# A change to a kernel

A Trainium2 kernel in raw Bass. Each change is traced through the code before it is run; then its result is given, and at the end why.

## The inputs

From the reference program:

~~~python
kernel_name = 'mk_adaln_attn_ffn_d1_seqx_r4_14e385'
~~~

The reference program's inputs, by name, type and shape:

~~~text
x: float32 [4, 512, 512]
fside_BxSxS_0: float32 [4, 512, 512]
cond_512: float32 [4, 128]
L0_cond_w: float32 [512]
L0_cond_u: float32 [512]
L0_attn_w_qkv: float32 [1536, 512]
L0_attn_w_o: float32 [512, 512]
L0_cond2_w: float32 [512]
L0_cond2_u: float32 [512]
L0_ffn_w_gate: float32 [2048, 512]
L0_ffn_w_up: float32 [2048, 512]
L0_ffn_w_down: float32 [512, 2048]
~~~

## The kernel

This version passes the check below. Parts that the changes do not touch are left out, as marked.

~~~python
import math
from contextlib import ExitStack
import concourse.bass as bass
from concourse import mybir
P = 128
ALU = mybir.AluOpType
ACT = mybir.ActivationFunctionType
AX_X = mybir.AxisListType.X
F32 = mybir.dt.float32
F32R = mybir.dt.float32r
BF16 = mybir.dt.bfloat16
FP8 = mybir.dt.float8e4
I32 = mybir.dt.int32
U16 = mybir.dt.uint16
EXP_CAP = 30.0
DEN_FLOOR = 1e-8
MASKED = -1e30
EXPONENT = 0x7F800000
BLOCK = 32
CAPPED_EXP = math.exp(EXP_CAP)
SMALLEST, LARGEST = 2.0 ** -120, 2.0 ** 120
E2M3_MAX, E2M1_MAX = 7.5, 6.0
ROUND_1_BIT = 1.5 * 2.0 ** 22
class Chain:
    def __init__(self, eng, sem, per_turn, turn):
        self.eng, self.sem, self.per_turn, self.turn, self.n = eng, sem, per_turn, turn, 0
    def link(self, ins):
        self.n += 1
        ins.then_inc(self.sem, 1)
        self.eng.wait_ge(self.sem, self.turn * self.per_turn + self.n)
def adaln_attention_ffn(nc, x, fside, cond, w1, u1, w2, u2, w_qkv, w_o, w_gate, w_up, w_down, out):
    B, _, CJ, T = x.shape
    C = CJ * P
    HD = 32
    GROUPS = C // P
    HG = P // HD
    TT = T // P
    F = w_gate.shape[2]
    FJ = F // P
    FC = FJ // 4
    WC = F // 512
    CAUSAL = [T - P * k for k in range(TT)]
    P_AT = [sum(CAUSAL[:k]) for k in range(TT)]
    P_LEN = sum(CAUSAL)
    UNITS = HG * TT
    SCALE = HD ** -0.5
    nc.disable_value_cache = True
    with ExitStack() as ctx:
        def sb(name, shape, dt):
            return ctx.enter_context(nc.sbuf_tensor(name, shape, dt))
        def sem(name):
            return ctx.enter_context(nc.semaphore(name))
        wqkv = sb("wqkv", [P, CJ, 3 * C], F32)
        wo = sb("wo", [P, GROUPS, C], F32)
        gate_q = sb("gate_q", [P, CJ, F], BF16)
        up_q = sb("up_q", [P, CJ, F], BF16)
        down_q = sb("down_q", [P, FJ, C], BF16)
        ident = sb("ident", [P, P], F32)
        identb = sb("identb", [P, P], BF16)
        hide_kq = sb("hide_kq", [P, P], BF16)
        hide_qk = sb("hide_qk", [P, P], BF16)
        ones = sb("ones", [P, HD], F32)
        pick = sb("pick", [P, HG, P], BF16)
        pickf = sb("pickf", [P, HG], F32)
        tf = sb("tf", [P, B], F32)
        tf2 = sb("tf2", [P, B], F32)
# ... lines 67 to 91 left out
        negmax = sb("negmax", [P, 2, TT, HG], F32)
        maxrow = sb("maxrow", [P, 2, T], BF16)
        HT = HG * T
        region_at = (nc.sbuf_base + 31) // 32 * 32
        region = sb("region", [P, 4 * HT + HG * P_LEN], F32)
        def cut(at, n, dt, pattern=None, **sizes):
            v = region[:, at:at + n]
            v = v if dt == F32 else v.bitcast(dt)
            return v.rearrange(pattern, **sizes) if pattern else v
        stacks = nc.alloc_sbuf_tensor_at("stacks", [P, 4, HG, T], F32R, offset=region_at)
        at_stack = [2, 0]
        qs, ks = [stacks[:, a] for a in at_stack], [stacks[:, a + 1] for a in at_stack]
        probs = cut(4 * HT, HG * P_LEN, F32, "p (i t) -> p i t", i=HG)
# ... lines 105 to 121 left out
        bank = [ctx.enter_context(nc.psum_tensor(f"bank{i}", [P, 512], F32)) for i in range(8)]
# ... lines 123 to 154 left out
        qk_low = sem("qk_low")
        stacked = [[sem(f"stacked{s}_{i}") for i in range(HG)] for s in range(2)]
        s_ready = sem("s_ready")
        max_taken = sem("max_taken")
        mt_ready = sem("mt_ready")
        mt_high = sem("mt_high")
        mt_low = sem("mt_low")
        st_ready = sem("st_ready")
        p_ready = sem("p_ready")
        pv_ready = sem("pv_ready")
# ... lines 165 to 169 left out
        xq_ready = sem("xq_ready")
        gu_ready = sem("gu_ready")
        silu_ready = sem("silu_ready")
        inter_ready = sem("inter_ready")
        iq_ready = sem("iq_ready")
        down_ready = sem("down_ready")
        out_ready = sem("out_ready")
        stored = sem("stored")
        WU = 4 * B
        block = ctx.enter_context(nc.Block())
        def landing(n):
            return inter[:, 4 * (n % 4):4 * (n % 4) + 4, :]
        def qk_banks(g):
            return (bank[6:8], bank[4:6], bank[0:2], bank[0:2])[g]
        def unit(b, u):
            return u // CJ % 2 == 0, u % CJ, CJ + b * (2 * CJ) + u
        def fside_tile(b, u):
            return fside[b if type(u) is int and u < CJ else b + 1, :, u % CJ, :]
        @block.sync
        def _(sp):
            sp.sem_inc(out_ready, 1)
            sp.sem_inc(down_ready, 1)
            for t, d in ((condb, cond), (wu[:, 0, :], w1), (wu[:, 1, :], w2), (wu[:, 2, :], u1), (wu[:, 3, :], u2)):
                sp.dma_start(t, d).then_inc(small_in, 16)
            for j in range(2):
                sp.dma_start(kt[:, j, :], fside[0, :, j, :]).then_inc(k_in[j], 16)
            sp.dma_start(h[:, :, :], x[0]).then_inc(h_in, 16)
            sources = [(w, c) for w in (w_gate, w_up) for c in range(WC)]
            for n, (w, c) in enumerate(sources):
                if n >= 4:
                    sp.wait_ge(quartered, n - 3)
                sp.dma_start(landing(n), w[:, :, 512 * c:512 * c + 512]).then_inc(chunk_in[n % 4], 16)
                if n == 3:
                    sp.dma_start(wqkv[:, :, :], w_qkv).then_inc(weights_in, 16)
                    sp.dma_start(wo[:, :, :], w_o).then_inc(weights_in, 16)
                    sp.dma_start(xt[:, :, :], x[0]).then_inc(x_in, 16)
            for c in range(FC):
                n = 2 * WC + c
                sp.wait_ge(quartered, n - 3)
                sp.dma_start(landing(n), w_down[:, 4 * c:4 * c + 4, :]).then_inc(chunk_in[n % 4], 16)
            def stack(b, g):
                s, at = g % 2, at_stack[g % 2]
                sp.wait_ge(qk_low, b * (2 * GROUPS) + 2 * g + 2)
                for i in range(HG):
                    if g >= 2:
                        sp.wait_ge(st_ready, b * (GROUPS * UNITS) + (g - 2) * UNITS + TT * (i + 1))
                    rows = slice(HD * i, HD * i + HD)
                    for r, (q, k) in enumerate(((0, 2), (0, 3), (1, 2), (1, 3))):
                        sp.dma_start(stacks[HD * r:HD * r + HD, at:at + 2, i, :].bitcast(F32),
                                     halves[rows, q:k + 1:k - q, :].bitcast(F32)).then_inc(stacked[s][i], 16)
            def turn(b, more):
                sp.wait_ge(down_ready, 1 + b)
                stack(b, 1)
                for g in range(2, GROUPS):
                    if g == GROUPS - 1 and more:
                        sp.wait_ge(qk_ready, b * (2 * GROUPS) + 2 * GROUPS)
                        sp.dma_start(h[:, :, :], x[b + 1]).then_inc(h_in, 16)
                    stack(b, g)
                if more:
                    sp.wait_ge(iq_ready, b * FC + FC)
                    stack(b + 1, 0)
                for j in range(CJ):
                    sp.wait_ge(out_ready, 1 + b * CJ + j + 1)
                    sp.dma_start(out[b, :, j, :], xt[:, j, :]).then_inc(stored, 16)
                sp.wait_ge(stored, b * (16 * CJ) + 16 * CJ)
                if more:
                    sp.dma_start(xt[:, :, :], x[b + 1]).then_inc(x_in, 16)
            sp.wait_ge(quartered, 2 * WC + 2)
            stack(0, 0)
            sp.wait_ge(quartered, 2 * WC + FC)
            with sp.Fori(0, B - 1) as b:
                turn(b, True)
            turn(B - 1, False)
            sp.wait_ge(weights_in, 32)
        @block.gpsimd
        def _(pool):
            nc.gpsimd.memset(ident[:, :], 0.0).then_inc(made, 1)
            nc.gpsimd.memset(hide_kq[:, :], 0.0).then_inc(made, 1)
            nc.gpsimd.memset(hide_qk[:, :], 0.0).then_inc(made, 1)
            nc.gpsimd.memset(pickf[:, :], 0.0).then_inc(made, 1)
            nc.gpsimd.memset(ones[:, :], 1.0).then_inc(made, 1)
            nc.gpsimd.memset(maxrow[:, :, :], 0.0).then_inc(made, 1)
            pool.wait_ge(made, 6)
            nc.gpsimd.affine_select(out=ident[:, :], in_=ident[:, :], compare_op=ALU.not_equal, fill=1.0,
                                    base=0, pattern=[[-1, P]], channel_multiplier=1).then_inc(made, 1)
            nc.gpsimd.affine_select(out=hide_kq[:, :], in_=hide_kq[:, :], compare_op=ALU.is_ge, fill=MASKED,
                                    base=0, pattern=[[1, P]], channel_multiplier=-1).then_inc(made, 1)
            nc.gpsimd.affine_select(out=hide_qk[:, :], in_=hide_qk[:, :], compare_op=ALU.is_ge, fill=MASKED,
                                    base=0, pattern=[[-1, P]], channel_multiplier=1).then_inc(made, 1)
            nc.gpsimd.affine_select(out=pickf[:, :], in_=pickf[:, :], compare_op=ALU.not_equal, fill=1.0,
                                    base=0, pattern=[[-1, HG]], channel_multiplier=1).then_inc(made, 1)
            pool.wait_ge(made, 10)
            nc.gpsimd.affine_select(out=pickf[:, :], in_=pickf[:, :], compare_op=ALU.not_equal, fill=1.0,
                                    base=-HD, pattern=[[-1, HG]], channel_multiplier=1).then_inc(made, 1)
        @block.scalar
        def _(act):
            def table(n):
                nc.scalar.add_instruction(mybir.InstLoadActFuncSet(name=nc.get_next_instruction_name(), act_func_set_id=n))
            def cap_exp(b, u):
                act.wait_ge(capped, unit(b, u)[2] + 1)
                nc.scalar.activation(ek[:, :], ek[:, :], ACT.Exp).then_inc(ek_ready, 1)
            def weigh(b, u):
                second, j, U = unit(b, u)
                act.wait_ge(k_in[u % 2], (CJ // 2) * 16 + b * (16 * CJ) + 16 * (u // 2) + 16)
                if not (type(U) is int and U == 0):
                    act.wait_ge(summed, U)
                nc.scalar.activation(eu[:, :], kt[:, u % 2, :], ACT.Exp,
                                     bias=wu[:, 2 + second, j:j + 1]).then_inc(eu_ready, 1)
                for f, tile in enumerate((fd, fn)):
                    act.wait_ge(fwd_ready, 2 * U + f + 1)
                    nc.scalar.activation(tile[:, :], tile[:, :], ACT.Copy,
                                         scale=omd2[:, CJ * second + j:CJ * second + j + 1]).then_inc(weighted, 1)
            def reciprocals(b, u, last=2 * CJ):
                U = unit(b, u)[2]
                act.wait_ge(den_ready, U + 1)
                nc.scalar.activation(rec[:, :], den[:, :], ACT.Ln).then_inc(rec_ready, 1)
                act.wait_ge(rec_ready, 2 * U + 1)
                nc.scalar.activation(rec[:, :], rec[:, :], ACT.Exp, scale=-1.0).then_inc(rec_ready, 1)
                if u + 2 < last:
                    act.dma_start(kt[:, u % 2, :], fside_tile(b, u + 2)).then_inc(k_in[u % 2], 16)
            table(6)
            act.wait_ge(small_in, 80)
            nc.scalar.activation(ew[:, :, :], wu[:, 0:2, :], ACT.Exp).then_inc(exp_w, 1)
            act.wait_ge(exp_w, 1)
            nc.scalar.activation(ew[:, :, :], ew[:, :, :], ACT.Exp, scale=-1.0).then_inc(exp_w, 1)
            act.wait_ge(setup, 1)
            nc.scalar.activation(tf[:, :], tf[:, :], ACT.Exp, scale=-1.0).then_inc(exp_w, 1)
            table(0)
            act.wait_ge(h_in, 16)
            nc.scalar.activation(h[:, :, :], h[:, :, :], ACT.Tanh, scale=0.5).then_inc(tanh_ready, 1)
            table(6)
            def halve(n):
                act.wait_ge(chunk_in[n % 4], 16 * (n // 4) + 16)
                high = landing(n).bitcast(U16).rearrange("... (t h) -> ... t h", h=2)[..., 1]
                nc.scalar.activation((q16, q16_2)[n % 2].bitcast(U16), high, ACT.Copy).then_inc(halved, 1)
            cap_exp(-1, CJ)
            halve(0)
# ... lines 307 to 321 left out
            def copy_values(b, first, last):
                for t in range(first, last):
                    act.wait_ge(v_ready, b * TT + t + 1)
                    nc.scalar.activation(v_sb[:, t, :], bank[4 + t % 2][:, :], ACT.Copy).then_inc(v_copied, 1)
            def high_parts(b, g):
                qk_bank = qk_banks(g)
                for s in range(2):
                    act.wait_ge(qk_ready, b * (2 * GROUPS) + 2 * g + s + 1)
                    if s == 0 and not (g == 0 and type(b) is int and b == 0):
                        for head in stacked[(g - 1) % 2]:
                            act.wait_ge(head, b * (STACK_INC * GROUPS // 2) + STACK_INC * ((g + 1) // 2))
                    nc.scalar.activation(halves[:, 2 * s, :], qk_bank[s][:, :], ACT.Copy).then_inc(qk_high, 1)
            def max_high(b, g):
                act.wait_ge(mt_ready, b * GROUPS + g + 1)
                if g >= 2:
                    act.wait_ge(st_ready, b * (GROUPS * UNITS) + (g - 1) * UNITS)
                nc.scalar.activation(maxrow[0:HG, g % 2, :], bank[2][0:HG, :], ACT.Copy).then_inc(mt_high, 1)
            def exps(b, g, first, last):
                for n in range(first, last):
                    i, t = n // TT, n % TT
                    act.wait_ge(st_ready, b * (GROUPS * UNITS) + g * UNITS + n + 1)
                    nc.scalar.activation(probs[:, i, P_AT[t]:P_AT[t] + CAUSAL[t]],
                                         bank[4 + n % 2][:, 0:CAUSAL[t]], ACT.Exp,
                                         scale=SCALE).then_inc(p_ready, 1)
            def sum_reciprocal(b, g):
                act.wait_ge(pv_ready, b * GROUPS + g + 1)
                nc.scalar.activation(rsum[:, :], bank[7][:, :], ACT.Ln).then_inc(rsum_ready, 1)
                act.wait_ge(rsum_ready, b * (2 * GROUPS) + 2 * g + 1)
                nc.scalar.activation(rsum[:, :], rsum[:, :], ACT.Exp, scale=-1.0).then_inc(rsum_ready, 1)
            def turn(b, more):
                last = 2 * CJ + 2 if more else CJ
                scans = 2 * CJ if more else CJ
                weigh(b, 0)
                high_parts(b, 1)
                cap_exp(b, 1)
                reciprocals(b, 0, last)
                weigh(b, 1)
                max_high(b, 0)
                cap_exp(b, 2)
                for g in range(GROUPS):
                    u = 2 * g + 1
                    if g:
                        act.wait_ge(pv_ready, b * GROUPS + g)
                    exps(b, g, 0, 4)
                    if g:
                        sum_reciprocal(b, g - 1)
                    exps(b, g, 4, 6)
                    if g < 2:
                        high_parts(b, g + 2)
                    exps(b, g, 6, 10)
                    if u < scans:
                        reciprocals(b, u, last)
                    exps(b, g, 10, 12)
                    if u + 1 < scans:
                        weigh(b, u + 1)
                    exps(b, g, 12, 14)
                    if u + 2 < scans:
                        cap_exp(b, u + 2)
                    exps(b, g, 14, 16)
                    if g + 1 < GROUPS:
                        max_high(b, g + 1)
                    if u + 1 == CJ and more:
                        table(0)
                        act.wait_ge(h_in, b * 16 + 32)
                        nc.scalar.activation(h[:, :, :], h[:, :, :], ACT.Tanh, scale=0.5).then_inc(tanh_ready, 1)
                        table(6)
                    if u + 1 < scans:
                        reciprocals(b, u + 1, last)
                        weigh(b, u + 2)
                    if u + 3 < scans or (u + 3 == scans + 2 and more):
                        cap_exp(b, u + 3 if u + 3 < scans else scans)
                sum_reciprocal(b, GROUPS - 1)
                if more:
                    copy_values(b + 1, 0, 2)
                table(18)
                for j in range(CJ):
                    act.wait_ge(x2_ready, b * CJ + j + 1)
                    nc.scalar.activation(tanh2[:, j, :], xt[:, j, :], ACT.Tanh, scale=0.5).then_inc(tanh2_ready, 1)
                if more:
                    copy_values(b + 1, 2, TT)
                    high_parts(b + 1, 0)
                for f in range(FJ):
                    act.wait_ge(gu_ready, b * FJ + f + 1)
                    if f >= 2:
                        act.wait_ge(inter_ready, b * FJ + f - 1)
                    nc.scalar.activation(silu[:, f % 2, :], bank[2 * (f % 4)][:, :], ACT.Silu).then_inc(silu_ready, 1)
                if more:
                    table(6)
            copy_values(0, 0, TT)
            high_parts(0, 0)
            with act.Fori(0, B - 1) as b:
                turn(b, True)
            table(6)
            turn(B - 1, False)
        def over(t, n=4):
            return t.rearrange("p (o t) -> p o t", o=1).to_broadcast([P, n, T])
        def carry():
            nc.vector.memset(carrier[:, :], 0.0)
        def exponents(ch, src, dst):
            high = src.bitcast(U16).rearrange("... (t h) -> ... t h", h=2)[..., 1]
            ch.link(nc.vector.tensor_scalar(dst.bitcast(U16), high, 0x7F80, None, ALU.bitwise_and))
        def spread_top(ch, groups):
            step = 1
            while step < groups:
                carry()
                ch.link(nc.vector.stream_shuffle(moved_e.bitcast(F32), top_e.bitcast(F32), [r ^ step for r in range(32)]))
                ch.link(nc.vector.tensor_tensor(top_e, top_e, moved_e, ALU.max))
                step *= 2
        def magnitude(ch, tile, first):
            exponents(ch, tile, top_e if first else tile_e)
            if not first:
                ch.link(nc.vector.tensor_tensor(top_e, top_e, tile_e, ALU.max))
        def act_scales(ch, groups):
            spread_top(ch, groups)
            ch.link(nc.vector.tensor_scalar(top_e, top_e, SMALLEST, LARGEST, ALU.max, ALU.min))
            nc.vector.tensor_scalar(scale_b[:, :], top_e, 16.0, None, ALU.mult)
            ch.link(nc.vector.tensor_scalar(inv.bitcast(U16), top_e.bitcast(U16), -1.0, float(250 << 7), ALU.mult, ALU.add))
        def round_acts(ch, src, dst):
            carry()
            ch.link(nc.vector.tensor_tensor(q8, src, over(inv), ALU.mult, saturate=False))
            carry()
            ch.link(nc.vector.tensor_scalar(q16, q8, E2M3_MAX / 64, -E2M3_MAX / 64, ALU.min, ALU.max))
            return nc.vector.tensor_tensor(dst, q16, over(scale_b), ALU.mult)
        class Lane:
            def __init__(self, dve, sem, q16, pair_e, top_e, moved_e, scale, top, bottom):
                self.dve, self.sem, self.n = dve, sem, 0
                self.q16, self.pair_e, self.top_e, self.moved_e = q16, pair_e, top_e, moved_e
                self.scale, self.top, self.bottom = scale, top, bottom
            def after(self):
                self.dve.wait_ge(self.sem, self.n)
            def step(self, ins):
                self.n += 1
                ins.then_inc(self.sem, 1)
        def top_exponents(lanes, copies):
            for i, l in enumerate(lanes):
                l.dve.wait_ge(halved, copies + i + 1)
                l.step(nc.vector.tensor_scalar(l.q16.bitcast(U16), l.q16.bitcast(U16), 0x7F80, None, ALU.bitwise_and))
            for l in lanes:
                l.after()
                nc.vector.tensor_tensor(l.pair_e, l.q16[:, 0:2, :], l.q16[:, 2:4, :], ALU.max).then_inc(topped, 1)
            for i, l in enumerate(lanes):
                l.dve.wait_ge(topped, copies + i + 1)
                l.step(nc.vector.tensor_tensor(l.top_e, l.pair_e[:, 0, :], l.pair_e[:, 1, :], ALU.max))
# ... lines 465 to 479 left out
        def round_weights(lanes, srcs, dsts, before, of=None):
# ... lines 481 to 497 left out
        def _(dve):
# ... lines 499 to 515 left out
            def batch_constants(part, b, k):
                cols = slice(CJ * part, CJ * part + CJ)
                col = b if type(b) is int else None
                src = decay_all[:, b, cols] if col is not None else decay_all[:, bass.ds(b, 1), cols].rearrange("p o c -> p (o c)")
                g = gain_all[:, b, :] if col is not None else gain_all[:, bass.ds(b, 1), :].rearrange("p o c -> p (o c)")
                nc.vector.tensor_copy(decay[:, cols], src)
                nc.vector.tensor_copy(gain[:, part:part + 1], g).then_inc(consts_set, 1)
                dve.wait_ge(consts_set, k + 1)
                nc.vector.tensor_tensor(omd2[:, cols], decay[:, cols], decay[:, cols], ALU.mult).then_inc(consts_set, 1)
                dve.wait_ge(consts_set, k + 2)
                nc.vector.tensor_scalar(omd2[:, cols], omd2[:, cols], -1.0, 1.0, ALU.mult, ALU.add).then_inc(consts_set, 1)
                dve.wait_ge(consts_set, k + 3)
            def cap(b, u):
                dve.wait_ge(k_in[u % 2], (CJ // 2) * 16 + b * (16 * CJ) + 16 * (u // 2) + 16)
                nc.vector.tensor_scalar(ek[:, :], kt[:, u % 2, :], EXP_CAP, None, ALU.min).then_inc(capped, 1)
            def forward(b, u):
                second, j, U = unit(b, u)
                d = decay[:, CJ * second + j:CJ * second + j + 1]
                dve.wait_ge(ek_ready, U + 1)
                if not (type(U) is int and U == 0):
                    dve.wait_ge(num_ready, U)
                nc.vector.tensor_tensor(ekv[:, :], ek[:, :], kt[:, u % 2, :], ALU.mult).then_inc(ekv_ready, 1)
                nc.vector.tensor_tensor_scan(fd[:, :], d.to_broadcast([P, T]), ek[:, :], 0.0, ALU.mult, ALU.add).then_inc(scanned, 1)
                dve.wait_ge(ekv_ready, U + 1)
                nc.vector.tensor_tensor_scan(fn[:, :], d.to_broadcast([P, T]), ekv[:, :], 0.0, ALU.mult, ALU.add).then_inc(scanned, 1)
                dve.wait_ge(scanned, 2 * U + 1)
                nc.vector.tensor_tensor(ends[:, 0:1], fd[:, T - 1:T], d, ALU.mult).then_inc(fwd_ready, 1)
                dve.wait_ge(scanned, 2 * U + 2)
                nc.vector.tensor_tensor(ends[:, 1:2], fn[:, T - 1:T], d, ALU.mult).then_inc(fwd_ready, 1)
            def backward(b, u):
                second, j, U = unit(b, u)
                d = decay[:, CJ * second + j:CJ * second + j + 1]
                if not (type(U) is int and U == 0):
                    dve.wait_ge(divided, U)
                    if u % (2 * CJ) != CJ:
                        dve.wait_ge(h_ready, b * CJ + CJ + min(u, 2 * CJ) - CJ if u > CJ else b * CJ + CJ)
                for f, (tile, dst) in enumerate(((fd, den), (fn, num))):
                    dve.wait_ge(weighted, 2 * U + f + 1)
                    dve.wait_ge(fwd_ready, 2 * U + f + 1)
                    nc.vector.tensor_tensor_scan(dst[:, ::-1], d.to_broadcast([P, T]), tile[:, ::-1],
                                                 ends[:, f:f + 1], ALU.mult, ALU.add).then_inc(bwd_ready, 1)
            def add_own(b, u):
                U = unit(b, u)[2]
                dve.wait_ge(eu_ready, U + 1)
                nc.vector.scalar_tensor_tensor(ekv[:, :], eu[:, :], CAPPED_EXP, kt[:, u % 2, :], ALU.min, ALU.mult).then_inc(euv_ready, 1)
                dve.wait_ge(bwd_ready, 2 * U + 1)
                nc.vector.scalar_tensor_tensor(den[:, :], eu[:, :], CAPPED_EXP, den[:, :], ALU.min, ALU.add).then_inc(summed, 1)
                dve.wait_ge(euv_ready, U + 1)
                dve.wait_ge(bwd_ready, 2 * U + 2)
                nc.vector.tensor_tensor(num[:, :], num[:, :], ekv[:, :], ALU.add).then_inc(num_ready, 1)
                dve.wait_ge(summed, U + 1)
                nc.vector.tensor_scalar(den[:, :], den[:, :], DEN_FLOOR, None, ALU.max).then_inc(den_ready, 1)
            def finish(b, u):
                second, j, U = unit(b, u)
                dve.wait_ge(rec_ready, 2 * U + 2)
                dve.wait_ge(den_ready, U + 1)
                nc.vector.tensor_tensor(den[:, :], den[:, :], rec[:, :], ALU.mult).then_inc(newton, 1)
                dve.wait_ge(num_ready, U + 1)
                nc.vector.scalar_tensor_tensor(num[:, :], num[:, :], gain[:, second:second + 1], rec[:, :], ALU.mult, ALU.mult).then_inc(newton, 1)
                dve.wait_ge(newton, 2 * U + 2)
                o = ratio2[:, j, :] if second else num[:, :]
                quotient = nc.vector.scalar_tensor_tensor(o, den[:, :], 2.0, num[:, :], ALU.subtract, ALU.mult)
                quotient.then_inc(divided, 1)
                if not second:
                    dve.wait_ge(tanh_ready, 1 + b + 1)
                    dve.wait_ge(divided, U + 1)
                    quotient = nc.vector.scalar_tensor_tensor(h[:, j, :], h[:, j, :], 1.0, num[:, :], ALU.add, ALU.mult)
                    quotient.then_inc(h_ready, 1)
# ... lines 584 to 611 left out
            for l, kept in ((a, inv), (c, c.bottom)):
                l.after()
                l.step(nc.vector.tensor_tensor(l.top_e, l.top_e, kept, ALU.max))
            a.after()
            c.after()
            a.step(nc.vector.tensor_tensor(a.top_e, a.top_e, c.top_e, ALU.max))
            spread_tops([a], BLOCK // FJ)
            round_weights(lanes, [landing(n + 2), landing(n + 3)], [down_q[:, 4 * i:4 * i + 4, :] for i in (2, 3)], n, a)
            for i, l in enumerate(lanes):
                dve.wait_ge(halved, n + 4 + i + 1)
                l.after()
                l.step(nc.vector.tensor_scalar(l.q16.bitcast(U16), l.q16.bitcast(U16), 0x7F80, None, ALU.bitwise_and))
            round_weights(lanes, [landing(n), landing(n + 1)], [down_q[:, 4 * i:4 * i + 4, :] for i in (0, 1)], n + 2, a)
            wq_done.extend(l.n for l in lanes)
            def low_parts(b, g):
                qk_bank = qk_banks(g)
                for s in range(2):
                    dve.wait_ge(qk_high, b * (2 * GROUPS) + 2 * g + s + 1)
                    nc.vector.tensor_tensor(halves[:, 2 * s + 1, :], qk_bank[s][:, :], halves[:, 2 * s, :].bitcast(F32),
                                            ALU.subtract).then_inc(qk_low, 1)
            def maxima(b, g, first, last):
                if g >= 2 and first == 0 and last:
                    dve.wait_ge(mt_ready, b * GROUPS + g - 1)
                for n in range(first, last):
                    i, t = n // TT, n % TT
                    dve.wait_ge(s_ready, b * (GROUPS * UNITS) + g * UNITS + n + 1)
                    nc.vector.tensor_reduce(negmax[:, g % 2, t, i:i + 1], bank[2 + n % 2][:, 0:P * (t + 1)], AX_X,
                                            ALU.max, negate=True).then_inc(max_taken, 1)
            def max_low(b, g):
                dve.wait_ge(mt_high, b * GROUPS + g + 1)
                nc.vector.tensor_tensor(maxrow[HD:HD + HG, g % 2, :], bank[2][0:HG, :], maxrow[0:HG, g % 2, :],
                                        ALU.subtract).then_inc(mt_low, 1)
            def normalise(b, g):
                G = b * GROUPS + g
                dve.wait_ge(rsum_ready, b * (2 * GROUPS) + 2 * g + 2)
                nc.vector.tensor_tensor(attn[:, g, :], bank[7][:, :], rsum[:, :], ALU.mult).then_inc(refined, 1)
                dve.wait_ge(refined, 2 * G + 1)
                nc.vector.scalar_tensor_tensor(rsum[:, :], attn[:, g, :], 2.0, rsum[:, :], ALU.subtract, ALU.mult).then_inc(refined, 1)
                dve.wait_ge(refined, 2 * G + 2)
                nc.vector.scalar_tensor_tensor(attn[:, g, :], bank[6][:, :], -1.0, rsum[:, :], ALU.mult, ALU.mult).then_inc(normed, 1)
            def turn(b, more):
                scans = 2 * CJ if more else CJ
                batch_constants(1, b, b * 6 + 3)
                maxima(b, 0, 0, 3)
                forward(b, 0)
                maxima(b, 0, 3, 6)
                low_parts(b, 1)
                cap(b, 1)
                maxima(b, 0, 6, 8)
                backward(b, 0)
                maxima(b, 0, 8, 11)
                add_own(b, 0)
                maxima(b, 0, 11, 14)
                forward(b, 1)
                maxima(b, 0, 14, 16)
                finish(b, 0)
                max_low(b, 0)
                cap(b, 2)
                for g in range(GROUPS):
                    u = 2 * g + 1
                    nxt = UNITS if g + 1 < GROUPS else 0
                    maxima(b, g + 1, 0, min(nxt, 3))
                    if u < scans:
                        backward(b, u)
                    maxima(b, g + 1, 3, min(nxt, 5))
                    if u < scans:
                        add_own(b, u)
                    maxima(b, g + 1, 5, min(nxt, 7))
                    if g < 2:
                        low_parts(b, g + 2)
                    maxima(b, g + 1, 7, min(nxt, 9))
                    if g:
                        normalise(b, g - 1)
                    if u + 1 == CJ and more:
                        batch_constants(0, b + 1, b * 6 + 6)
                    maxima(b, g + 1, 9, min(nxt, 11))
                    if u + 1 < scans:
                        forward(b, u + 1)
                    maxima(b, g + 1, 11, min(nxt, 13))
                    if u < scans:
                        finish(b, u)
                    if u + 2 < scans:
                        cap(b, u + 2)
                    maxima(b, g + 1, 13, min(nxt, 16))
                    if u + 1 < scans:
                        backward(b, u + 1)
                    if g + 1 < GROUPS:
                        max_low(b, g + 1)
                    if u + 1 < scans:
                        add_own(b, u + 1)
                        forward(b, u + 2)
                        finish(b, u + 1)
                    if u + 3 < scans or (u + 3 == scans + 2 and more):
                        cap(b, u + 3 if u + 3 < scans else scans)
                normalise(b, GROUPS - 1)
                qc = Chain(dve, quant, QUANT_STEPS, b)
                def join(j):
                    dve.wait_ge(tanh2_ready, b * CJ + j + 1)
                    dve.wait_ge(divided, CJ + b * (2 * CJ) + CJ)
                    qc.link(nc.vector.scalar_tensor_tensor(ratio2[:, j, :], tanh2[:, j, :], 1.0, ratio2[:, j, :], ALU.add, ALU.mult))
                    magnitude(qc, ratio2[:, j, :], j == 0)
                dve.wait_ge(x_in, b * 16 + 16)
                for j in range(CJ):
                    dve.wait_ge(proj_ready, b * CJ + j + 1)
                    nc.vector.tensor_tensor(xt[:, j, :], bank[j][:, :], xt[:, j, :], ALU.add).then_inc(x2_ready, 1)
                    if j:
                        join(j - 1)
# ... lines 719 to 723 left out
                for f in range(FJ):
                    dve.wait_ge(silu_ready, b * FJ + f + 1)
                    nc.vector.tensor_tensor(inter[:, f, :], bank[2 * (f % 4) + 1][:, :], silu[:, f % 2, :],
                                            ALU.mult).then_inc(inter_ready, 1)
                    dve.wait_ge(inter_ready, b * FJ + f + 1)
                    magnitude(qc, inter[:, f, :], f == 0)
                act_scales(qc, BLOCK // FJ)
                for c in range(FC):
                    round_acts(qc, inter[:, 4 * c:4 * c + 4, :], inter_q[:, 4 * c:4 * c + 4, :]).then_inc(iq_ready, 1)
                assert qc.n == QUANT_STEPS, qc.n
                for j in range(CJ):
                    dve.wait_ge(down_ready, b + 2)
                    nc.vector.tensor_tensor(xt[:, j, :], bank[j][:, :], xt[:, j, :], ALU.add).then_inc(out_ready, 1)
            low_parts(0, 0)
            with dve.Fori(0, B - 1) as b:
                turn(b, True)
            turn(B - 1, False)
        @block.tensor
        def _(pe):
            def project_values(b, first, last):
                pe.wait_ge(h_ready, b * CJ + CJ)
                for t in range(first, last):
                    if t >= 2:
                        pe.wait_ge(v_copied, b * TT + t - 1)
                    for j in range(CJ):
                        mm = nc.tensor.matmul(bank[4 + t % 2][:, :], h[:, j, P * t:P * t + P], wqkv[:, j, 2 * C:3 * C],
                                              start=(j == 0), stop=(j == CJ - 1))
                    mm.then_inc(v_ready, 1)
            def project_qk(b, g, s, first=0, last=CJ):
                if s == 0 and g == 3:
                    pe.wait_ge(qk_low, b * (2 * GROUPS) + 2 * g)
                for j in range(first, last):
                    mm = nc.tensor.matmul(qk_banks(g)[s][:, :], wqkv[:, j, C * s + P * g:C * s + P * g + P], h[:, j, :],
                                          start=(j == 0), stop=(j == CJ - 1))
                if last == CJ:
                    mm.then_inc(qk_ready, 1)
            def scores(b, g, n):
                s, i, t = g % 2, n // TT, n % TT
                if t == 0:
                    pe.wait_ge(stacked[s][i], b * (STACK_INC * GROUPS // 2) + STACK_INC * (g // 2 + 1))
                if g > 0 or n >= 2:
                    pe.wait_ge(max_taken, b * (GROUPS * UNITS) + g * UNITS + n - 1)
                o = bank[2 + n % 2]
                nc.tensor.matmul(o[:, 0:P * (t + 1)], qs[s][:, i, P * t:P * t + P], ks[s][:, i, 0:P * (t + 1)],
                                 start=True, stop=False)
                nc.tensor.matmul(o[:, P * t:P * t + P], identb[:, :], hide_qk[:, :],
                                 start=False, stop=True).then_inc(s_ready, 1)
            def transpose_maxima(b, g):
                pe.wait_ge(max_taken, b * (GROUPS * UNITS) + (g + 1) * UNITS)
                for t in range(TT):
                    mm = nc.tensor.transpose(bank[2][0:HG, P * t:P * t + P], negmax[:, g % 2, t, :], ident[:, :])
                mm.then_inc(mt_ready, 1)
            def scores_by_key(b, g, n):
                s, i, t = g % 2, n // TT, n % TT
                if n == 0:
                    pe.wait_ge(mt_low, b * GROUPS + g + 1)
                    if g == 0:
                        pe.wait_ge(qk_low, b * (2 * GROUPS) + 4)
                if g > 0 or n >= 2:
                    pe.wait_ge(p_ready, b * (GROUPS * UNITS) + g * UNITS + n - 1)
                o = bank[4 + n % 2][:, 0:CAUSAL[t]]
                nc.tensor.matmul(o, ks[s][:, i, P * t:P * t + P], qs[s][:, i, P * t:T], start=True, stop=False)
                nc.tensor.matmul(o, pick[:, i, :], maxrow[:, s, P * t:T], start=False, stop=False)
                nc.tensor.matmul(o[:, 0:P], identb[:, :], hide_kq[:, :], start=False, stop=True).then_inc(st_ready, 1)
            def weigh_values(b, g):
                if g >= 1:
                    pe.wait_ge(normed, b * GROUPS + g)
                pe.wait_ge(p_ready, b * (GROUPS * UNITS) + g * UNITS + UNITS)
                for t in range(TT):
                    for o, sums in ((bank[6], False), (bank[7], True)):
                        for i in range(HG):
                            w = ones[:, :] if sums else v_sb[:, t, (HG * g + i) * HD:(HG * g + i + 1) * HD]
                            mm = nc.tensor.matmul(o[HD * i:HD * i + HD, P * t:T], w,
                                                  probs[:, i, P_AT[t]:P_AT[t] + CAUSAL[t]],
                                                  start=(t == 0), stop=(t == TT - 1), tile_position=(0, HD * i))
                mm.then_inc(pv_ready, 1)
            def turn(b, more):
                pe.wait_ge(out_ready, 1 + b * CJ)
                for n in range(UNITS):
                    scores(b, 0, n)
                    if 3 <= n < 3 + 2 * CJ:
                        project_qk(b, 2, (n - 3) // CJ, (n - 3) % CJ, (n - 3) % CJ + 1)
                transpose_maxima(b, 0)
                for g in range(GROUPS):
                    for n in range(UNITS):
                        scores_by_key(b, g, n)
                        if g + 1 < GROUPS:
                            scores(b, g + 1, n)
                        if g == 1 and n in (2, 6):
                            project_qk(b, 3, n // 4)
                    if g + 1 < GROUPS:
                        transpose_maxima(b, g + 1)
                    weigh_values(b, g)
                if more:
                    project_values(b + 1, 0, 2)
                pe.wait_ge(normed, b * GROUPS + GROUPS)
                for j in range(CJ):
                    for g in range(GROUPS):
                        mm = nc.tensor.matmul(bank[j][:, :], wo[:, g, P * j:P * j + P], attn[:, g, :],
                                              start=(g == 0), stop=(g == GROUPS - 1))
                    mm.then_inc(proj_ready, 1)
                if more:
                    project_values(b + 1, 2, TT)
                    for s in range(2):
                        project_qk(b + 1, 0, s)
                for steps, done in zip(wq_steps, wq_done):
                    pe.wait_ge(steps, done)
                pe.wait_ge(xq_ready, b + 1)
                for f in range(FJ):
                    if f == 2 and more:
                        pe.wait_ge(v_copied, b * TT + 2 * TT)
                    if f == 3 and more:
                        pe.wait_ge(qk_low, b * (2 * GROUPS) + 2 * GROUPS + 2)
                    if f >= 4:
                        pe.wait_ge(inter_ready, b * FJ + f - 3)
                    for o, w in ((0, gate_q), (1, up_q)):
                        for j in range(CJ):
                            mm = nc.tensor.matmul(bank[2 * (f % 4) + o][:, :], w[:, j, P * f:P * f + P], xq[:, j, :],
                                                  start=(j == 0), stop=(j == CJ - 1))
                    mm.then_inc(gu_ready, 1)
                pe.wait_ge(inter_ready, b * FJ + FJ)
                if more:
                    for s in range(2):
                        project_qk(b + 1, 1, s)
                for f in range(FJ):
                    if f % 4 == 0:
                        pe.wait_ge(iq_ready, b * FC + f // 4 + 1)
                    for j in range(CJ):
                        mm = nc.tensor.matmul(bank[j][:, :], down_q[:, f, P * j:P * j + P], inter_q[:, f, :],
                                              start=(f == 0), stop=(f == FJ - 1))
                mm.then_inc(down_ready, 1)
            pe.wait_ge(setup, SETUP_STEPS)
            pe.wait_ge(weights_in, 32)
            project_values(0, 0, TT)
            for g in range(2):
                if g == 1:
                    pe.wait_ge(v_copied, TT)
                for s in range(2):
                    project_qk(0, g, s)
# ... lines 863 to 865 left out
SETUP_STEPS = 6
QUANT_STEPS = 64
STACK_INC = 4 * 16
def kernel(**inputs):
# ... lines 870 to 873 left out
    B, T, C = a["x"].shape
    F = a["L0_ffn_w_gate"].shape[0]
    J, FJ = C // P, F // P
# ... lines 877 to 893 left out
    args = [nc.dram_tensor(f"in_{n}", v.shape, mybir.dt.from_np(v.dtype), kind="ExternalInput").ap() for n, v in arrays.items()]
    result = nc.dram_tensor("out_0", (B, P, J, T), F32, kind="ExternalOutput").ap()
# ... lines 896 to 902 left out
~~~

## The check

Each version is built for the chip and then run in the instruction-level simulator with its race detector on. The run must end, and the outputs must be finite and agree with the reference within bounds. A version can fail by a data race, a semaphore race, a deadlock, NaN or inf, wrong values, a read of memory that it has not written, or a refusal by the build. The simulator fills memory that was never written with NaN and refuses most reads of bytes that still belong to an earlier tile. The race detector takes semaphore waits and drains, with what follows from them, as order. Queue order serves between TensorE's matmuls and transposes, except in the row-tile case below; on another engine it does not order a compute instruction's write after an earlier compute instruction's read, whatever the distance. It also counts as data races, when nothing orders them, two engines on one PSUM bank and 32-partition quadrant, reads included; two matmuls from different row tiles of one tiling mode into one bank and quadrant; and two Pool instructions in which different Q7 cores both read or both write the same 16 partitions, the cores being counted from each operand's start partition. A wait on an engine's compute instruction covers its earlier compute instructions. Most reads of SBUF or PSUM bytes last written under another tensor's name are refused, padding included.

## Change 1, to the kernel above

~~~diff
--- before.py
+++ after.py
@@ -42,7 +42,12 @@
     CAUSAL = [T - P * k for k in range(TT)]
     P_AT = [sum(CAUSAL[:k]) for k in range(TT)]
     P_LEN = sum(CAUSAL)
-    UNITS = HG * TT
+    BY_QUERY = ([(TT - 1, (0,)), (TT - 2, (0,)), (TT - 1, (1,)), (TT - 2, (1,)), (1, (0, 1)),
+                 (TT - 1, (2,)), (TT - 2, (2,)), (TT - 1, (3,)), (TT - 2, (3,)), (1, (2, 3)), (0, (0, 1, 2, 3))])
+    BY_KEY = ([(3, (0, 1, 2, 3)), (2, (0, 1)), (0, (0,)), (1, (0,)), (0, (1,)), (1, (1,)),
+               (2, (2, 3)), (0, (2,)), (1, (2,)), (0, (3,)), (1, (3,))])
+    UNITS = len(BY_QUERY)
+    assert TT == 4 and HG == 4 and len(BY_KEY) == UNITS
     SCALE = HD ** -0.5
     nc.disable_value_cache = True
     with ExitStack() as ctx:
@@ -179,6 +184,10 @@
         block = ctx.enter_context(nc.Block())
         def landing(n):
             return inter[:, 4 * (n % 4):4 * (n % 4) + 4, :]
+        def by_head(bank, heads, width):
+            return bank[:, 0:len(heads) * width].rearrange("p (i t) -> p i t", i=len(heads))
+        def max_bank(g):
+            return bank[2 + (g + UNITS - 1) % 2]
         def qk_banks(g):
             return (bank[6:8], bank[4:6], bank[0:2], bank[0:2])[g]
         def unit(b, u):
@@ -212,7 +221,8 @@
                 sp.wait_ge(qk_low, b * (2 * GROUPS) + 2 * g + 2)
                 for i in range(HG):
                     if g >= 2:
-                        sp.wait_ge(st_ready, b * (GROUPS * UNITS) + (g - 2) * UNITS + TT * (i + 1))
+                        read = max(n for n, (_, heads) in enumerate(BY_KEY) if i in heads) + 1
+                        sp.wait_ge(st_ready, b * (GROUPS * UNITS) + (g - 2) * UNITS + read)
                     rows = slice(HD * i, HD * i + HD)
                     for r, (q, k) in enumerate(((0, 2), (0, 3), (1, 2), (1, 3))):
                         sp.dma_start(stacks[HD * r:HD * r + HD, at:at + 2, i, :].bitcast(F32),
@@ -335,13 +345,13 @@
                 act.wait_ge(mt_ready, b * GROUPS + g + 1)
                 if g >= 2:
                     act.wait_ge(st_ready, b * (GROUPS * UNITS) + (g - 1) * UNITS)
-                nc.scalar.activation(maxrow[0:HG, g % 2, :], bank[2][0:HG, :], ACT.Copy).then_inc(mt_high, 1)
+                nc.scalar.activation(maxrow[0:HG, g % 2, :], max_bank(g)[0:HG, :], ACT.Copy).then_inc(mt_high, 1)
             def exps(b, g, first, last):
                 for n in range(first, last):
-                    i, t = n // TT, n % TT
+                    t, heads = BY_KEY[n]
                     act.wait_ge(st_ready, b * (GROUPS * UNITS) + g * UNITS + n + 1)
-                    nc.scalar.activation(probs[:, i, P_AT[t]:P_AT[t] + CAUSAL[t]],
-                                         bank[4 + n % 2][:, 0:CAUSAL[t]], ACT.Exp,
+                    nc.scalar.activation(probs[:, heads[0]:heads[-1] + 1, P_AT[t]:P_AT[t] + CAUSAL[t]],
+                                         by_head(bank[4 + (g + n) % 2], heads, CAUSAL[t]), ACT.Exp,
                                          scale=SCALE).then_inc(p_ready, 1)
             def sum_reciprocal(b, g):
                 act.wait_ge(pv_ready, b * GROUPS + g + 1)
@@ -362,22 +372,22 @@
                     u = 2 * g + 1
                     if g:
                         act.wait_ge(pv_ready, b * GROUPS + g)
-                    exps(b, g, 0, 4)
+                    exps(b, g, 0, 3)
                     if g:
                         sum_reciprocal(b, g - 1)
-                    exps(b, g, 4, 6)
+                    exps(b, g, 3, 4)
                     if g < 2:
                         high_parts(b, g + 2)
-                    exps(b, g, 6, 10)
+                    exps(b, g, 4, 7)
                     if u < scans:
                         reciprocals(b, u, last)
-                    exps(b, g, 10, 12)
+                    exps(b, g, 7, 8)
                     if u + 1 < scans:
                         weigh(b, u + 1)
-                    exps(b, g, 12, 14)
+                    exps(b, g, 8, 9)
                     if u + 2 < scans:
                         cap_exp(b, u + 2)
-                    exps(b, g, 14, 16)
+                    exps(b, g, 9, 11)
                     if g + 1 < GROUPS:
                         max_high(b, g + 1)
                     if u + 1 == CJ and more:
@@ -633,13 +643,14 @@
                 if g >= 2 and first == 0 and last:
                     dve.wait_ge(mt_ready, b * GROUPS + g - 1)
                 for n in range(first, last):
-                    i, t = n // TT, n % TT
+                    t, heads = BY_QUERY[n]
                     dve.wait_ge(s_ready, b * (GROUPS * UNITS) + g * UNITS + n + 1)
-                    nc.vector.tensor_reduce(negmax[:, g % 2, t, i:i + 1], bank[2 + n % 2][:, 0:P * (t + 1)], AX_X,
+                    nc.vector.tensor_reduce(negmax[:, g % 2, t, heads[0]:heads[-1] + 1],
+                                            by_head(bank[2 + (g + n) % 2], heads, P * (t + 1)), AX_X,
                                             ALU.max, negate=True).then_inc(max_taken, 1)
             def max_low(b, g):
                 dve.wait_ge(mt_high, b * GROUPS + g + 1)
-                nc.vector.tensor_tensor(maxrow[HD:HD + HG, g % 2, :], bank[2][0:HG, :], maxrow[0:HG, g % 2, :],
+                nc.vector.tensor_tensor(maxrow[HD:HD + HG, g % 2, :], max_bank(g)[0:HG, :], maxrow[0:HG, g % 2, :],
                                         ALU.subtract).then_inc(mt_low, 1)
             def normalise(b, g):
                 G = b * GROUPS + g
@@ -652,47 +663,47 @@
             def turn(b, more):
                 scans = 2 * CJ if more else CJ
                 batch_constants(1, b, b * 6 + 3)
-                maxima(b, 0, 0, 3)
+                maxima(b, 0, 0, 2)
                 forward(b, 0)
-                maxima(b, 0, 3, 6)
+                maxima(b, 0, 2, 4)
                 low_parts(b, 1)
                 cap(b, 1)
-                maxima(b, 0, 6, 8)
+                maxima(b, 0, 4, 5)
                 backward(b, 0)
-                maxima(b, 0, 8, 11)
+                maxima(b, 0, 5, 7)
                 add_own(b, 0)
-                maxima(b, 0, 11, 14)
+                maxima(b, 0, 7, 9)
                 forward(b, 1)
-                maxima(b, 0, 14, 16)
+                maxima(b, 0, 9, 11)
                 finish(b, 0)
                 max_low(b, 0)
                 cap(b, 2)
                 for g in range(GROUPS):
                     u = 2 * g + 1
                     nxt = UNITS if g + 1 < GROUPS else 0
-                    maxima(b, g + 1, 0, min(nxt, 3))
+                    maxima(b, g + 1, 0, min(nxt, 2))
                     if u < scans:
                         backward(b, u)
-                    maxima(b, g + 1, 3, min(nxt, 5))
+                    maxima(b, g + 1, 2, min(nxt, 3))
                     if u < scans:
                         add_own(b, u)
-                    maxima(b, g + 1, 5, min(nxt, 7))
+                    maxima(b, g + 1, 3, min(nxt, 5))
                     if g < 2:
                         low_parts(b, g + 2)
-                    maxima(b, g + 1, 7, min(nxt, 9))
+                    maxima(b, g + 1, 5, min(nxt, 6))
                     if g:
                         normalise(b, g - 1)
                     if u + 1 == CJ and more:
                         batch_constants(0, b + 1, b * 6 + 6)
-                    maxima(b, g + 1, 9, min(nxt, 11))
+                    maxima(b, g + 1, 6, min(nxt, 7))
                     if u + 1 < scans:
                         forward(b, u + 1)
-                    maxima(b, g + 1, 11, min(nxt, 13))
+                    maxima(b, g + 1, 7, min(nxt, 9))
                     if u < scans:
                         finish(b, u)
                     if u + 2 < scans:
                         cap(b, u + 2)
-                    maxima(b, g + 1, 13, min(nxt, 16))
+                    maxima(b, g + 1, 9, min(nxt, 11))
                     if u + 1 < scans:
                         backward(b, u + 1)
                     if g + 1 < GROUPS:
@@ -758,33 +769,36 @@
                 if last == CJ:
                     mm.then_inc(qk_ready, 1)
             def scores(b, g, n):
-                s, i, t = g % 2, n // TT, n % TT
-                if t == 0:
-                    pe.wait_ge(stacked[s][i], b * (STACK_INC * GROUPS // 2) + STACK_INC * (g // 2 + 1))
+                s, (t, heads) = g % 2, BY_QUERY[n]
+                for i in heads:
+                    if all(i not in earlier for _, earlier in BY_QUERY[:n]):
+                        pe.wait_ge(stacked[s][i], b * (STACK_INC * GROUPS // 2) + STACK_INC * (g // 2 + 1))
                 if g > 0 or n >= 2:
                     pe.wait_ge(max_taken, b * (GROUPS * UNITS) + g * UNITS + n - 1)
-                o = bank[2 + n % 2]
-                nc.tensor.matmul(o[:, 0:P * (t + 1)], qs[s][:, i, P * t:P * t + P], ks[s][:, i, 0:P * (t + 1)],
-                                 start=True, stop=False)
-                nc.tensor.matmul(o[:, P * t:P * t + P], identb[:, :], hide_qk[:, :],
-                                 start=False, stop=True).then_inc(s_ready, 1)
+                for k, i in enumerate(heads):
+                    o = by_head(bank[2 + (g + n) % 2], heads, P * (t + 1))[:, k, :]
+                    nc.tensor.matmul(o, qs[s][:, i, P * t:P * t + P], ks[s][:, i, 0:P * (t + 1)], start=True, stop=False)
+                    mm = nc.tensor.matmul(o[:, P * t:P * t + P], identb[:, :], hide_qk[:, :], start=False, stop=True)
+                mm.then_inc(s_ready, 1)
             def transpose_maxima(b, g):
                 pe.wait_ge(max_taken, b * (GROUPS * UNITS) + (g + 1) * UNITS)
                 for t in range(TT):
-                    mm = nc.tensor.transpose(bank[2][0:HG, P * t:P * t + P], negmax[:, g % 2, t, :], ident[:, :])
+                    mm = nc.tensor.transpose(max_bank(g)[0:HG, P * t:P * t + P], negmax[:, g % 2, t, :], ident[:, :])
                 mm.then_inc(mt_ready, 1)
             def scores_by_key(b, g, n):
-                s, i, t = g % 2, n // TT, n % TT
+                s, (t, heads) = g % 2, BY_KEY[n]
                 if n == 0:
                     pe.wait_ge(mt_low, b * GROUPS + g + 1)
                     if g == 0:
                         pe.wait_ge(qk_low, b * (2 * GROUPS) + 4)
                 if g > 0 or n >= 2:
                     pe.wait_ge(p_ready, b * (GROUPS * UNITS) + g * UNITS + n - 1)
-                o = bank[4 + n % 2][:, 0:CAUSAL[t]]
-                nc.tensor.matmul(o, ks[s][:, i, P * t:P * t + P], qs[s][:, i, P * t:T], start=True, stop=False)
-                nc.tensor.matmul(o, pick[:, i, :], maxrow[:, s, P * t:T], start=False, stop=False)
-                nc.tensor.matmul(o[:, 0:P], identb[:, :], hide_kq[:, :], start=False, stop=True).then_inc(st_ready, 1)
+                for k, i in enumerate(heads):
+                    o = by_head(bank[4 + (g + n) % 2], heads, CAUSAL[t])[:, k, :]
+                    nc.tensor.matmul(o, ks[s][:, i, P * t:P * t + P], qs[s][:, i, P * t:T], start=True, stop=False)
+                    nc.tensor.matmul(o, pick[:, i, :], maxrow[:, s, P * t:T], start=False, stop=False)
+                    mm = nc.tensor.matmul(o[:, 0:P], identb[:, :], hide_kq[:, :], start=False, stop=True)
+                mm.then_inc(st_ready, 1)
             def weigh_values(b, g):
                 if g >= 1:
                     pe.wait_ge(normed, b * GROUPS + g)
@@ -801,16 +815,16 @@
                 pe.wait_ge(out_ready, 1 + b * CJ)
                 for n in range(UNITS):
                     scores(b, 0, n)
-                    if 3 <= n < 3 + 2 * CJ:
-                        project_qk(b, 2, (n - 3) // CJ, (n - 3) % CJ, (n - 3) % CJ + 1)
+                    if 2 <= n < 2 + 2 * CJ:
+                        project_qk(b, 2, (n - 2) // CJ, (n - 2) % CJ, (n - 2) % CJ + 1)
                 transpose_maxima(b, 0)
                 for g in range(GROUPS):
                     for n in range(UNITS):
                         scores_by_key(b, g, n)
                         if g + 1 < GROUPS:
                             scores(b, g + 1, n)
-                        if g == 1 and n in (2, 6):
-                            project_qk(b, 3, n // 4)
+                        if g == 1 and n in (1, 3):
+                            project_qk(b, 3, n // 2)
                     if g + 1 < GROUPS:
                         transpose_maxima(b, g + 1)
                     weigh_values(b, g)
~~~

### Trace

1. The hunks in order.
 - Header: `BY_QUERY` and `BY_KEY` replace the head-times-block numbering; `UNITS` goes from HG*TT = 16 to 11.
 - Helpers: `by_head` views a PSUM bank as [128, heads, width]; `max_bank(g)` picks bank 2 or 3.
 - `stack` (SP): the `st_ready` threshold per head.
 - `max_high` (ACT): reads `max_bank(g)`.
 - `exps` (ACT): several heads per unit, banks `4 + (g + n) % 2`, `probs`, `p_ready`.
 - ACT `turn`: new cut points.
 - `maxima`, `max_low` (DVE): multi-head reduce into `negmax`, banks `2 + (g + n) % 2`.
 - DVE `turn`: new cut points.
 - PE `scores`, `transpose_maxima`, `scores_by_key`: loops over heads, with one increment per unit.
 - PE `turn`: places of the `project_qk` pieces for groups 2 and 3.

2. Do the tables cover every (block, head) pair once? With T = 512, TT = 4 and CAUSAL = [512, 384, 256, 128]. `BY_QUERY`: block 3 at n = 0, 2, 5, 7 for heads 0 to 3; block 2 at 1, 3, 6, 8; block 1 at 4 (heads 0, 1) and 9 (heads 2, 3); block 0 at 10. `BY_KEY`: block 3 at 0; block 2 at 1 and 6; blocks 0 and 1 at 2..5 and 7..10. Both cover 16 pairs in 11 units. Widths by query are 512, 384, 2*256 and 4*128; by key 4*128, 2*256, 512 and 384. Each fits one 512-column fp32 bank.

3. Is the bank alternation kept across groups with an odd `UNITS`? The global unit is 11g + n, whose parity equals that of g + n. `scores` waits for `max_taken` at `g * UNITS + n - 1`, so units up to 11g + n - 2 are reduced, and the newest of them used the same bank. For g = 1, n = 0: value 10, unit 9 of group 0, bank 3; the new bank is 2 + 1 = 3. `scores_by_key` has the same arithmetic on `p_ready`, for g = 1, n = 0 bank 5. In group 0, n < 2 has no such wait: banks 2 and 3 are covered by `pe.wait_ge(out_ready, 1 + b * CJ)`, and banks 4 and 5 by the `qk_low` wait at n = 0.

4. Can several heads in one bank spoil each other's accumulation? The Trainium skill, on PSUM, says that a first matmul clears written-bits over the whole bank and not data. In `scores` each head issues `start=True, stop=False` and then its mask matmul before the next head starts. In `scores_by_key` the three matmuls of a head are likewise complete before the next. No head is added to after another's start. The masks also land properly: query block t masks columns P*t to P*t+P of its slice, key block t masks the first 128.

5. Does one increment per unit suffice? `mm.then_inc(s_ready, 1)` and `mm.then_inc(st_ready, 1)` sit on the last head's last matmul, and matmuls complete in program order. DVE and ACT therefore see all heads. Each semaphore rises 4 * 11 = 44 per batch, matching `b * (GROUPS * UNITS)`.

6. Operand shapes. `tensor_reduce` reads [128, k, P(t+1)] and reduces the last axis into `negmax[:, g % 2, t, heads[0]:heads[-1] + 1]`, which is [128, k]. The activation reads [128, k, CAUSAL[t]] from fp32 PSUM and writes the same shape of `probs`; head lists are consecutive, so the slice holds exactly those heads. Matmul outputs `by_head(...)[:, k, :]` are contiguous runs inside one bank.

7. Is `max_bank(g)` free at each use? It is bank 2 + (g + 10) % 2 = 2 + g % 2, the last unit's bank. The transposes wait for `max_taken` at (g + 1) * 11, so that unit has been reduced. ACT then reads the bank, DVE after `mt_high`, and PE's next score work follows `pe.wait_ge(mt_low, b * GROUPS + g + 1)` in `scores_by_key(b, g, 0)`. `weigh_values` between them uses banks 6 and 7 only. `scores(g+1, 1)` reuses this bank after that wait, so no two engines share it.

8. Are stacked tiles present before their reads and kept until the last? First uses in `BY_QUERY` are head 0 at n = 0, head 1 at 2, head 2 at 5 and head 3 at 7; the `all(...)` test places the waits exactly there. `scores_by_key` of the group is later on PE. For overwriting, `read` gives 4, 6, 9 and 11 for heads 0 to 3, the last reading unit plus one. `st_ready` at that count closes both kinds of PE read.

9. Do the cut points cover 11 units? ACT: 0-3, 3-4, 4-7, 7-8, 8-9, 9-11. DVE prefix: 0-2, 2-4, 4-5, 5-7, 7-9, 9-11. DVE loop: 0-2, 2-3, 3-5, 5-6, 6-7, 7-9, 9-11. With `nxt` = 0 every range is empty, and the `mt_ready` wait is skipped by `last`.

10. `project_qk(b, 2, ...)` runs at n = 2..9, giving s = 0 for j = 0..3 and s = 1 for j = 0..3, all below 11. For group 3, n = 1 gives n // 2 = 0 and n = 3 gives 1. Its `qk_low` wait of b*8 + 6 needs `low_parts(b, 2)`, which DVE issues before `maxima(b, 1, 5, ...)`. PE reaches g = 1 only after all maxima of group 1, so the wait closes.

11. Can the new interleaving deadlock, in the prefix or at g = 0? In the prefix, `low_parts(b, 1)` needs ACT's `high_parts(b, 1)`, which follows `weigh(b, 0)`; DVE has issued `forward(b, 0)` earlier. `max_low` follows all maxima and `finish(b, 0)`, and ACT's `max_high` follows `weigh(b, 1)`, fed by the earlier `forward(b, 1)`. At g = 0, `high_parts(b, 2)` follows exps 0..3 and needs projections already issued. DVE reaches `low_parts(b, 2)` after maxima (1, 0..4); score (1, 4) follows key unit 4, which needs exps 0..2. Key unit 6, before exps 6, follows score (1, 5), which needs maxima through (1, 3).

12. The later half of g = 0: `weigh(b, 2)` follows exps 7 and needs `forward(b, 2)` after maxima (1, 6). Score (1, 6) follows key unit 6, needing exps 4. `cap_exp(b, 3)` follows exps 8 and needs `cap` after maxima (1, 8) and `finish(b, 1)`; score (1, 8) follows key unit 8, needing exps 6, and `reciprocals(b, 1)` is already issued. Nothing waits forward.

13. At g = 1 ACT holds exps 0..3 before `high_parts(b, 3)`, which needs PE past n = 3. Key unit 3 needs p_ready 13 (exps 0, 1), and score (2, 3) needs max_taken 24 (maxima (2, 0), (2, 1)), which DVE issues first. `stack(b, 2)` needs group 0's `st_ready` and `qk_low` b*8 + 6, both past. SP then loads `h` after qk_ready b*8 + 8, before ACT's tanh at the end of g = 1. Groups 2 and 3 have fewer cross-calls.

14. Other reuse: `negmax` is rewritten after `mt_ready`; `maxrow` after `st_ready` at (g - 1) * 11, all of group g - 2; `probs` after `pv_ready`. `sum_reciprocal` moves one unit earlier but keeps its `pv_ready` wait, and `weigh_values` keeps its `normed` wait before banks 6 and 7. The scan calls keep their mutual order and waits.

15. Lines 105 to 121, and the partly left out DVE `turn`, could hold aliases of `region`; the printed writes together keep their bytes. The riskiest new access is the maxima transpose into a bank that alternates with g, closed by the `max_taken` wait at (g + 1) * UNITS before it and the `mt_low` wait after. No fault was found, so a pass is forecast.

Verdict before the run: it passes the check (chance of passing: 90 in 100).

### Result

The version passed the check.

## Why change 1 passed

A near version deadlocked:

~~~text
DeadlockException: Deadlock detected!
simulate(): machine quiescent with 19 timeline(s) still parked — deadlock:
  Core 0: ACT waits for PE, PE waits for ACT.
  The program has branches, so an instruction said to be still to come may never run.
  Core 0: ACT is stuck at I-963 (Activation, kernel.py:343): qk_ready (Sem140) is 7 and must be >= 8. PE I-5651 (Matmult, kernel.py:767) adds 1 on each pass of its loop, and PE is stuck in that loop at I-6107; 11 more instructions would add to it.
  Core 0: 
~~~

From that version to this one:

~~~diff
--- before.py
+++ after.py
@@ -824,6 +824,6 @@
                         if g + 1 < GROUPS:
                             scores(b, g + 1, n)
-                        if g == 1 and n in (2, 6):
-                            project_qk(b, 3, n // 4)
+                        if g == 1 and n in (1, 3):
+                            project_qk(b, 3, n // 2)
                     if g + 1 < GROUPS:
                         transpose_maxima(b, g + 1)
~~~

The tightest place is group 1, where `high_parts(b, 3)` needs both query and key projections of group 3. ACT calls it after `exps(b, g, 3, 4)`, with only units 0 to 3 of that group exponentiated, so `p_ready` stands at 11 + 4 = 15 in batch 0. The line that keeps it right is `if g == 1 and n in (1, 3):` with `project_qk(b, 3, n // 2)`. The second projection follows key unit 3, whose wait is 11 + 3 - 1 = 13, already met.

The near version had `n in (2, 6)` and `n // 4`. Its second projection came after `scores_by_key(b, 1, 6)`, which waits for `p_ready` 11 + 6 - 1 = 16, that is, exps unit 4. ACT issues unit 4 only after `high_parts(b, 3)`.

The message fits: `qk_ready` is 7 (four before the loop, two for group 2, one for group 3) and ACT needs 2*3 + 1 + 1 = 8. It says "ACT waits for PE, PE waits for ACT"; that the PE wait is key unit 6's is likely, since the message does not name it. The rule, that an engine must issue what its partner waits for ahead of any wait of its own that needs the partner's later work, comes from the code's waits.

On a chip. No chip run of this version is shown, and a pass in the simulator leaves that open.

The trace in hindsight. The forecast was right. Step 13 decided it: it places `high_parts(b, 3)` after exps 0..3, finds that it "needs PE past n = 3", and closes that with p_ready 13 and max_taken 24. Both recount: 11 + 3 - 1 = 13 and 22 + 3 - 1 = 24. Steps 11 and 12 test the same kind of cycle at g = 0, and their counts hold, as do the unit tables in step 2 and the `read` values 4, 6, 9 and 11 in step 8. Step 15 left aliases in the omitted lines open; the pass settles that for the check.

To carry over. When units on two in-order engines are merged, recount the semaphore value at every place where other work is inserted between units: the producer's insertion must come before the first unit whose wait needs work that the consumer issues after its own insertion.
